# Output phase of the last FFN slot: scheduling of the residual tile loads and the finishing units for batches 4 to 6

A Trainium2 kernel in raw Bass, reviewed for correctness before it was run.

## The reference

~~~python
import numpy as np
import jax
import jax.numpy as jnp
def _softmax(x, axis=-1):
    return jax.nn.softmax(x, axis=axis)
def _gelu(x):
    return jax.nn.gelu(x, approximate=True)
def _silu(x):
    return jax.nn.silu(x)
def _sigmoid(x):
    return jax.nn.sigmoid(x)
def _layernorm(x, axis=-1, eps=1e-05):
    m = jnp.mean(x, axis=axis, keepdims=True)
    v = jnp.var(x, axis=axis, keepdims=True)
    return (x - m) / jnp.sqrt(v + eps)
def _scatter_add(tgt, idx, src, axis=0):
    return tgt.at[idx].add(src)
def _segment_sum(src, seg, n):
    return jax.ops.segment_sum(src, seg, n)
kernel_name = 'mk_xattn_ffn_d1_seqx_r2_4e2d91'
def setup_inputs(seed: int=0):
    np.random.seed(seed)
    _w = jnp.asarray
    def _rec_inputs():
        import jax
        import jax.numpy as jnp
        _rk = jax.random.key(seed)
        x = -0.000125 + 0.9999 * jax.random.normal(jax.random.fold_in(_rk, 1), (8, 512, 2048), jnp.float32)
        _lenS = 512 - jax.random.randint(jax.random.fold_in(_rk, 7), (8,), 0, max(1, 512 // 4) + 1, jnp.int32)
        _lenS2 = 512 - jax.random.randint(jax.random.fold_in(_rk, 8), (8,), 0, max(1, 512 // 4) + 1, jnp.int32)
        _ctx_4096P = jax.random.normal(jax.random.fold_in(_rk, 11), (8, 16, 2048), jnp.float32)
        _ctx_4096c = jax.random.dirichlet(jax.random.fold_in(_rk, 511), 0.3 * jnp.ones((16,), jnp.float32), (8, 512))
        _ctx_4096t = jnp.einsum('bsk,bkd->bsd', _ctx_4096c, _ctx_4096P)
        _ctx_4096t = _ctx_4096t * jax.lax.rsqrt(jnp.mean(jnp.square(_ctx_4096t)) + 1e-12) * 0.953939
        ctx_4096 = -1.52775e-05 + 0.999936 * (_ctx_4096t + 0.3 * jax.random.normal(jax.random.fold_in(_rk, 611), (8, 512, 2048), jnp.float32))
        return (x, ctx_4096)
    x, ctx_4096 = _rec_inputs()
    def _L0_xattn_setup():
        import jax, jax.numpy as jnp
        import numpy as np
        B, C, D = (8, 512, 2048)
        GROUPS = 8
        ATTN_SCALE = 1.0
        RESID = 1.0
        EPS = 1e-05
        key = jax.random.key(seed)
        ks = jax.random.split(key, 9)
        s = 1.0 / np.sqrt(C)
        return {'inp_q': jax.random.normal(ks[0], (B, C, D), jnp.float32), 'inp_k': jax.random.normal(ks[1], (B, C, D), jnp.float32), 'inp_v': jax.random.normal(ks[2], (B, C, D), jnp.float32), 'Wt': jax.random.normal(ks[3], (C, C), jnp.float32) * s, 'Wp': jax.random.normal(ks[4], (C, C), jnp.float32) * s, 'Wg': jax.random.normal(ks[5], (C, C), jnp.float32) * s, 'Wz': jax.random.normal(ks[6], (C, C // GROUPS), jnp.float32) * s, 'gn_w': jax.random.normal(ks[7], (C,), jnp.float32), 'gn_b': jax.random.normal(ks[8], (C,), jnp.float32)}
    _L0_xattn_all = _L0_xattn_setup()
    _L0_xattn_in = {k: v for k, v in _L0_xattn_all.items() if k in ('Wt', 'Wp', 'Wg', 'Wz', 'gn_w', 'gn_b')}
    del _L0_xattn_all
    def _L0_ffn_setup():
        import jax, jax.numpy as jnp
        import numpy as np
        B, L, H, Dh, M = (4, 1024, 16, 128, 512)
        D = H * Dh
        key = jax.random.key(seed)
        kx, ku, kd, kp = jax.random.split(key, 4)
        x = jax.random.normal(kx, (B, L, D), dtype=jnp.float32)
        up = jax.random.normal(ku, (H, Dh, M), dtype=jnp.float32)
        down = jax.random.normal(kd, (H, M, Dh), dtype=jnp.float32)
        perm = jax.random.permutation(kp, D)
        return {'x': x, 'up': up, 'down': down, 'perm': perm}
    _L0_ffn_all = _L0_ffn_setup()
    _L0_ffn_in = {k: v for k, v in _L0_ffn_all.items() if k in ('up', 'down', 'perm')}
    del _L0_ffn_all
    return {'x': x, 'ctx_4096': ctx_4096, 'L0_xattn_Wt': _L0_xattn_in['Wt'], 'L0_xattn_Wp': _L0_xattn_in['Wp'], 'L0_xattn_Wg': _L0_xattn_in['Wg'], 'L0_xattn_Wz': _L0_xattn_in['Wz'], 'L0_xattn_gn_w': _L0_xattn_in['gn_w'], 'L0_xattn_gn_b': _L0_xattn_in['gn_b'], 'L0_ffn_up': _L0_ffn_in['up'], 'L0_ffn_down': _L0_ffn_in['down'], 'L0_ffn_perm': _L0_ffn_in['perm']}
def reference(x, ctx_4096, L0_xattn_Wt, L0_xattn_Wp, L0_xattn_Wg, L0_xattn_Wz, L0_xattn_gn_w, L0_xattn_gn_b, L0_ffn_up, L0_ffn_down, L0_ffn_perm):
    import jax
    import jax.numpy as jnp
    def _L0_xattn_ref(inp_q, inp_k, inp_v, Wt, Wp, Wg, Wz, gn_w, gn_b):
        import jax, jax.numpy as jnp
        import numpy as np
        B, C, D = (8, 512, 2048)
        GROUPS = 8
        ATTN_SCALE = 1.0
        RESID = 1.0
        EPS = 1e-05
        residual = inp_v * RESID
        t = jnp.einsum('oc,bcd->bod', Wt, inp_v)
        p = jnp.einsum('oc,bcd->bod', Wp, inp_q)
        g = jnp.einsum('oc,bcd->bod', Wg, inp_k)
        b, c, d = t.shape
        cg = c // GROUPS
        tg = t.reshape(b, GROUPS, cg * d)
        pg = p.reshape(b, GROUPS, cg * d)
        gg = g.reshape(b, GROUPS, cg * d)
        att = jnp.sum(pg * gg, axis=-1, keepdims=True) * ATTN_SCALE
        x = (att * tg).reshape(b, c, d)
        xg = x.reshape(b, GROUPS, cg, d)
        Wzg = Wz.reshape(GROUPS, cg, cg)
        y = jnp.einsum('goi,bgid->bgod', Wzg, xg).reshape(b, c, d)
        yg = y.reshape(b, GROUPS, cg * d)
        mu = jnp.mean(yg, axis=-1, keepdims=True)
        var = jnp.var(yg, axis=-1, keepdims=True)
        yn = ((yg - mu) * jax.lax.rsqrt(var + EPS)).reshape(b, c, d)
        return yn * gn_w[None, :, None] + gn_b[None, :, None] + residual
    def _L0_ffn_ref(x, up, down, perm):
        import jax, jax.numpy as jnp
        import numpy as np
        B, L, H, Dh, M = (4, 1024, 16, 128, 512)
        D = H * Dh
        b, l, Dm = x.shape
        h, d = (up.shape[0], up.shape[1])
        unperm = jnp.argsort(perm)
        t = x.reshape(b * l, Dm)
        t = t[:, perm]
        t = t.reshape(b * l, h, d)
        t = jnp.einsum('bhd,hdm->bhm', t, up)
        t = jax.nn.gelu(t, approximate=False)
        t = jnp.einsum('bhm,hmd->bhd', t, down)
        t = t.reshape(b * l, h * d)
        t = t[:, unperm]
        out = t.reshape(b, l, Dm)
        return out
    x = x + _L0_xattn_ref(_layernorm(x, axis=-1), ctx_4096, ctx_4096, L0_xattn_Wt, L0_xattn_Wp, L0_xattn_Wg, L0_xattn_Wz, L0_xattn_gn_w, L0_xattn_gn_b)
    x = x + _L0_ffn_ref(_layernorm(x, axis=-1), L0_ffn_up, L0_ffn_down, L0_ffn_perm)
    return x
_drawn_inputs = setup_inputs
def setup_inputs(seed=0):
    import zlib
    import numpy as np
    out = dict(_drawn_inputs(seed))
    spreads = {}
    factors = {'L0_xattn_gn_b': 8.0}
    for name, (base, spread) in spreads.items():
        noise = np.random.default_rng([zlib.crc32(name.encode()), seed]).standard_normal(out[name].shape)
        drawn = base * np.exp(spread * noise) if base else spread * noise
        out[name] = jnp.asarray(drawn.astype(out[name].dtype))
    for name, factor in factors.items():
        out[name] = (out[name] * factor).astype(out[name].dtype)
    return out
~~~

## The kernel before

This version failed with a data race:

~~~text
RaceCondition: Single-core race (core 0)
WRITE(XR0) without proper synchronization with prior op WRITE(XR0) that updates s_xr0 to 528, but this WRITE only waited on s_xr0 >= 512. Both are SDMA packets (numbered per (queue, engine) ring, over the whole run, in the order their producers registered them): prior is packets on HWDGE queue of SP (qSPDynamicHW) engines 0,1,2,3,4,5,6,7,8,9,10,11,12,13,14,15 (#573 on engine 0); current is packets on HWDGE queue of SP (qSPDynamicHW) engines 0,1,2,3,4,5,6,7,8,9,10,11,12,13,14,15 (#578 on engine 0): same ring (engine 0), but no packet from #573 up to (not including) #578 carries DMB or WB, and a [cut]
Prior Instruction I-1481 :  SP DMACopy wait:S[s_x1_0]>=112 out=[dt.float32@XR0_set:[[512, 128], [1, 512]]] in=[dt.float32@x1_scratch_set+6291456:[[2048, 128], [1, 512]]] queue=qSPDynamicHW mode=Copy oob_is_err=True cce_op=AluOpType.bypass single_packet=False ant_dge_precooked=True  update:S[s_xr0]+=16
Current Instruction I-1493 :  SP DMACopy wait:S[s_x1_3]>=112 out=[dt.float32@XR0_set:[[512, 128], [1, 512]]] in=[dt.float32@x1_scratch_set+7077888:[[2048, 128], [1, 512]]] queue=qSPDynamicHW mode=Copy oob_is_err=True cce_op=AluOpType.bypass single_packet=False ant_dge_precooked=True  update:S[s_xr0]+=16
~~~

~~~python
from contextlib import ExitStack
import concourse.bass as bass
from concourse import mybir
F32 = mybir.dt.float32
F32R = mybir.dt.float32r
I32 = mybir.dt.int32
U32 = mybir.dt.uint32
ALU = mybir.AluOpType
ACT = mybir.ActivationFunctionType
B = 8
C = 512
D = 2048
P = 128
NT = C // P
W = 512
NQ = D // W
ND = D // P
M = 512
NM = M // P
EPS = 1e-5
LAG = 3
NC = 6
class Plan:
    def __init__(self, nc, ctx):
        self.nc, self.ctx = nc, ctx
        self.queue = {e: [] for e in ("pe", "act", "dve", "pool", "sp")}
        self.sems, self.count, self.seen = {}, {}, {}
        self.dma_sems = set()
    def sem(self, name):
        if name not in self.sems:
            self.sems[name] = self.ctx.enter_context(self.nc.semaphore("s_" + name))
            self.count[name] = 0
        return self.sems[name]
    def wait(self, e, *tokens):
        for t in tokens:
            if t is None:
                continue
            if isinstance(t, list):
                self.wait(e, *t)
                continue
            name, value = t
            if self.seen.get((e, name), 0) < value:
                self.seen[(e, name)] = value
                self.queue[e].append(lambda eng, s=self.sems[name], v=value: eng.wait_ge(s, v))
    def put(self, e, sem, make, waits=(), by=1):
        self.wait(e, *waits)
        s = self.sem(sem) if sem else None
        def run(eng):
            ins = make(eng)
            if s is not None:
                ins.then_inc(s, by)
        self.queue[e].append(run)
        if sem:
            self.count[sem] += by
            return (sem, self.count[sem])
        return None
    def dma(self, e, sem, out, in_, waits=()):
        self.dma_sems.add(sem)
        return self.put(e, sem, lambda eng: eng.dma_start(out, in_), waits, 16)
def build(nc, x, cx, Wt, WpT, Wg, WzT, gnw, gnb, up, down, perm, out):
    with ExitStack() as ctx:
        build_in(nc, ctx, x, cx, Wt, WpT, Wg, WzT, gnw, gnb, up, down, perm, out)
def build_in(nc, ctx, x, cx, Wt, WpT, Wg, WzT, gnw, gnb, up, down, perm, out):
    def sb(name, shape, dt=F32):
        return ctx.enter_context(nc.sbuf_tensor(name, shape, dt))
    def f(ap):
        return ap.bitcast(F32)
    pl = Plan(nc, ctx)
    put, dma, wait = pl.put, pl.dma, pl.wait
    bank = [ctx.enter_context(nc.psum_tensor(f"bank{k}", [P, 512], F32)) for k in range(8)]
    X = sb("X", [P, NT, D])
    Z = sb("Z", [P, NT, D])
    Ct = [sb(f"C{k}", [P, W]) for k in range(NC)]
    XL = [sb(f"XL{k}", [P, W]) for k in range(NT)]
    H8 = [sb(f"H{k}", [P, 512], F32R) for k in range(8)]
    T8 = [sb(f"T{k}", [P, 512], F32R) for k in range(8)]
    WCH = sb("WCH", [P, NT, C], F32R)
    WCL = sb("WCL", [P, NT, C], F32R)
    WP = sb("WP", [P, NT, C])
    WG = sb("WG", [P, NT, C])
    WR = sb("WR", [P, 2, 512])
    WH = [sb(f"WH{k}", [P, 2, 512], F32R) for k in range(2)]
    WL = [sb(f"WL{k}", [P, 2, 512], F32R) for k in range(2)]
    GR = [sb(f"GR{k}", [P, 512]) for k in range(3)]
    HR = [sb(f"HR{k}", [P, 512]) for k in range(3)]
    RB = sb("RB", [P, 4, 512])
    XR = [sb(f"XR{k}", [P, W]) for k in range(3)]
    OT = [sb(f"OT{k}", [P, 512]) for k in range(2)]
    XT = [sb(f"XT{k}", [P, 512]) for k in range(2)]
    ident = sb("ident", [P, P])
    avg = sb("avg", [P, P])
    perm_sb = sb("perm_sb", [P, ND], I32)
    gw = sb("gw", [P, NT])
    gb = sb("gb", [P, NT])
    half = sb("half", [P, NT])
    bn1 = sb("bn1", [P, NT, NQ * 6])
    bny = sb("bny", [P, NT, NQ * 6])
    bn2 = sb("bn2", [P, NT, NQ * 6])
    mv1 = sb("mv1", [P, NT, 2])
    mvy = sb("mvy", [P, NT, 2])
    mv2 = sb("mv2", [P, NT, 2])
    ve = sb("ve", [P, 3, NT])
    rs = sb("rs", [P, 3, NT])
    nm = sb("nm", [P, 2, NT])
    am = sb("am", [P, 2, NT])
    gm = sb("gm", [P, 2, NT])
    sm = sb("sm", [P, 6, NT])
    bc = sb("bc", [P, B, NT])
    ot_d = [nc.dram_tensor(f"ot_scratch{b}", [D, C], F32, kind="Internal") for b in range(B)]
    xg_d = [nc.dram_tensor(f"xg_scratch{b}", [D, C], F32, kind="Internal") for b in range(B)]
    x1_d = nc.dram_tensor("x1_scratch", [B, C, D], F32, kind="Internal")
    bank_free = [[] for _ in range(8)]
    C_free = [[] for _ in range(NC)]
    XL_free = [[] for _ in range(NT)]
    H8_free = [[] for _ in range(8)]
    T8_free = [[] for _ in range(8)]
    X_free = [[] for _ in range(NT)]
    Z_free = [[] for _ in range(NT)]
    WR_free, W_free = [[], []], [[[], []], [[], []]]
    GR_free = [[] for _ in range(3)]
    HR_free = [[] for _ in range(3)]
    RB_free = []
    XR_free = [[] for _ in range(3)]
    OT_free = [[] for _ in range(2)]
    XT_free = [[] for _ in range(2)]
    S = {}
    def setup():
        z = put("dve", "bd0", lambda e: e.memset(Z[:, 0, 1024:1536], 0.0))
        S["wt"] = [dma("sp", "wt", Z[:, :, 0:C], Wt.rearrange("(t p) c -> p t c", p=P))]
        for g in range(2 * NT):
            h = g % 2
            S["wt"].append(dma("sp", f"wz{g}", Z[64 * h:64 * h + 64, 0, 1024 + 64 * g:1088 + 64 * g], WzT[g], [z]))
        S["wp"] = dma("sp", "wp", WP[:], WpT.rearrange("(t p) o -> p t o", p=P))
        S["wg"] = dma("sp", "wg", WG[:], Wg.rearrange("(t p) o -> p t o", p=P))
        S["perm"] = dma("sp", "perm", perm_sb[:], perm)
        S["gw"] = dma("sp", "gw", gw[:], gnw)
        S["gb"] = dma("sp", "gb", gb[:], gnb)
    def constants():
        S["half"] = put("dve", "half", lambda e: e.memset(half[:], -0.5))
        z0 = put("pool", "id0", lambda e: e.memset(ident[:], 0.0))
        S["id"] = put("pool", "id", lambda e: e.affine_select(
            out=ident[:], in_=ident[:], compare_op=ALU.not_equal, fill=1.0, base=0,
            pattern=[[-1, P]], channel_multiplier=1), [z0])
        a0 = put("dve", "avg", lambda e: e.memset(avg[:], 0.0))
        put("dve", "avg", lambda e: e.memset(avg[0:64, 0:64], 1.0 / 64), [a0])
        S["avg"] = put("dve", "avg", lambda e: e.memset(avg[64:128, 64:128], 1.0 / 64))
    def fold():
        wait("pe", S["wt"])
        for ct in range(NT):
            bk = 6 + ct % 2
            wait("pe", bank_free[bk])
            for ot in range(NT):
                pe = put("pe", "wc" if ot == NT - 1 else None, lambda e, bk=bk, ct=ct, ot=ot: e.matmul(
                    bank[bk][:, ot * P:(ot + 1) * P], Z[:, ot, ct * P:(ct + 1) * P],
                    Z[:, 0, 1024 + ot * P:1024 + (ot + 1) * P], start=True, stop=True))
            a = put("act", "wch", lambda e, bk=bk, ct=ct: e.copy(WCH[:, ct, :], bank[bk][:]), [pe])
            S["wc"] = put("dve", "wcl", lambda e, bk=bk, ct=ct: e.tensor_tensor(
                WCL[:, ct, :], bank[bk][:], f(WCH[:, ct, :]), ALU.subtract), [a])
            S["wch"] = a
            bank_free[bk] = [S["wc"]]
        for ct in range(NT):
            Z_free[ct] = [pe]
    state = {}
    def load_x(i, ct):
        state["x", i, ct] = dma("sp", f"x{ct}", X[:, ct, :], x[i, ct * P:(ct + 1) * P, :], X_free[ct])
    def bn_x(i, ct, q):
        state["bn1", ct] = put("dve", "bn1", lambda e: e.bn_stats(
            bn1[:, ct, 6 * q:6 * q + 6], X[:, ct, q * W:(q + 1) * W]), [state["x", i, ct]])
    def norm_a(kind, ct, bn, mv, last, free):
        k = {"1": 0, "2": 1}[kind]
        t = put("dve", "mv" + kind, lambda e: e.bn_aggr(mv[:, ct, :], bn[:, ct, :]), [last, free])
        t1 = put("pool", "ve" + kind, lambda e: e.tensor_scalar(
            ve[:, k, ct:ct + 1], mv[:, ct, 1:2], EPS, None, ALU.add), [t])
        return put("pool", "rs" + kind, lambda e: e.tensor_tensor(
            rs[:, k, ct:ct + 1], ve[:, k, ct:ct + 1], half[:, 0:1], ALU.pow), [t1, S["half"]])
    def norm_b(kind, ct, mv, t2):
        k = {"1": 0, "2": 1}[kind]
        t3 = put("dve", "nm" + kind, lambda e: e.scalar_tensor_tensor(
            out=nm[:, k, ct:ct + 1], in0=mv[:, ct, 0:1], scalar=-1.0, in1=rs[:, k, ct:ct + 1],
            op0=ALU.mult, op1=ALU.mult), [t2])
        return [t2, t3]
    def norm_x_a(i, ct):
        state["n1", ct] = norm_a("1", ct, bn1, mv1, state["bn1", ct], state.get(("xln", ct)))
    def norm_x_b(i, ct):
        state["ln1", i, ct] = norm_b("1", ct, mv1, state["n1", ct])
    cslot = {}
    nload = [0]
    def load_c(i, q, ct):
        if (i, q, ct) in cslot or i >= B:
            return
        k = nload[0] % NC
        nload[0] += 1
        cslot[i, q, ct] = k
        state["c", i, q, ct] = dma("sp", f"c{k}", Ct[k][:], cx[i, ct * P:(ct + 1) * P, q * W:(q + 1) * W], C_free[k])
        C_free[k] = []
    def xln(i, q):
        for ct in range(NT):
            t = put("act", "xln", lambda e, ct=ct: e.activation(
                XL[ct][:], X[:, ct, q * W:(q + 1) * W], ACT.Identity, bias=nm[:, 0, ct:ct + 1],
                scale=rs[:, 0, ct:ct + 1]), [state["x", i, ct], state["ln1", i, ct], XL_free[ct]])
            XL_free[ct] = []
            state["xln", i, q, ct] = t
            state["xln", ct] = t
    def split_c(i, q, ct):
        k = cslot[i, q, ct]
        a = put("act", "chi", lambda e: e.copy(H8[ct][:], Ct[k][:]), [state["c", i, q, ct], H8_free[ct]])
        d = put("dve", "clo", lambda e: e.tensor_tensor(
            H8[4 + ct][:], Ct[k][:], f(H8[ct][:]), ALU.subtract), [a, H8_free[4 + ct]])
        state["cs", i, q, ct] = d
        C_free[k] += [a, d]
    def add_c(i, q, ct):
        k = cslot[i, q, ct]
        xs = X[:, ct, q * W:(q + 1) * W]
        d = put("dve", "xc", lambda e: e.tensor_tensor(xs, xs, Ct[k][:], ALU.add),
                [state["xln", i, q, ct], state["c", i, q, ct], state["bn1", ct]])
        state["xc", i, q, ct] = d
        C_free[k] += [d]
    def turn(i, n):
        q, dt = divmod(n, 4)
        s = 4 * (n % 2)
        pe = []
        for w in range(2):
            bk = 4 + w
            wait("pe", bank_free[bk], S["id"])
            for ct in range(NT):
                k = cslot[i, q, ct]
                src = XL[ct] if w == 0 else Ct[k]
                need = state["xln", i, q, ct] if w == 0 else state["c", i, q, ct]
                t = put("pe", "tr" if ct == NT - 1 else None,
                        lambda e, bk=bk, ct=ct, src=src: e.transpose(
                            bank[bk][:, ct * P:(ct + 1) * P], src[:, dt * P:(dt + 1) * P], ident[:]), [need])
            pe.append(t)
        for ct in range(NT):
            if dt == 3:
                XL_free[ct] = [pe[0]]
                C_free[cslot[i, q, ct]] += [pe[1]]
        for w in range(2):
            h, l, bk = s + 2 * w, s + 2 * w + 1, 4 + w
            a = put("act", "thi", lambda e, h=h, bk=bk: e.copy(T8[h][:], bank[bk][:]), [pe[w], T8_free[h]])
            d = put("dve", "tlo", lambda e, h=h, l=l, bk=bk: e.tensor_tensor(
                T8[l][:], bank[bk][:], f(T8[h][:]), ALU.subtract), [a, T8_free[l]])
            bank_free[bk] = [d]
            state["ts", n, w] = [a, d]
    def s_mm(i, n):
        s = 4 * (n % 2)
        xh, xl, ch, cl = T8[s:s + 4]
        wait("pe", state["ts", n, 0], state["ts", n, 1])
        for c1 in range(NT):
            if n == 0:
                wait("pe", bank_free[c1])
            cs = slice(c1 * P, (c1 + 1) * P)
            for j, (a, b_) in enumerate(((xl, ch), (xh, cl), (xh, ch))):
                t = put("pe", "smm" if j == 2 else None, lambda e, a=a, b_=b_, j=j, c1=c1, cs=cs: e.matmul(
                    bank[c1][:], a[:, cs], b_[:], start=(n == 0 and j == 0), stop=(n == ND - 1 and j == 2)))
            state["smm", c1] = t
        for k in range(s, s + 4):
            T8_free[k] = [t]
    def y_mm(i, q, ot):
        bk = 6 + ot % 2
        os_ = slice(ot * P, (ot + 1) * P)
        wait("pe", bank_free[bk], S["wc"], S["wch"])
        for ct in range(NT):
            wait("pe", state["cs", i, q, ct])
            for j, (a, b_) in enumerate(((WCL, 0), (WCH, 4), (WCH, 0))):
                t = put("pe", "ymm" if (ct, j) == (NT - 1, 2) else None,
                        lambda e, a=a, b_=b_, j=j, ct=ct: e.matmul(
                            bank[bk][:], a[:, ct, os_], H8[b_ + ct][:],
                            start=(ct == 0 and j == 0), stop=(ct == NT - 1 and j == 2)))
        zs = Z[:, ot, q * W:(q + 1) * W]
        a = put("act", "yev", lambda e: e.copy(zs, bank[bk][:]), [t, Z_free[ot]])
        bank_free[bk] = [a]
        state["bny"] = put("dve", "bny", lambda e: e.bn_stats(bny[:, ot, 6 * q:6 * q + 6], zs),
                           [a, state.get("bnyfree")])
        state["y", i, q, ot] = a
        for k in range(8):
            H8_free[k] = [t]
    def s_out(i):
        for c1 in range(NT):
            a = put("act", "sev", lambda e, c1=c1: e.copy(XL[c1][:], bank[c1][:]), [state["smm", c1], XL_free[c1]])
            bank_free[c1] = [a]
            XL_free[c1] = []
            state["s", c1] = a
    nx = [0]
    rb_at = {}
    nrb = [0]
    def load_o(b, q, late=False):
        if late:
            k = nrb[0] % NT
            nrb[0] += 1
            place, free, sem = X[:, k, :].rearrange("p (t c) -> p t c", t=4), X_free[k], f"rx{k}"
        else:
            place, free, sem = RB[:], RB_free, "rb"
        rb_at[b, q] = (place, free, dma("sp", sem, place, ot_d[b][q * W:(q + 1) * W, :].rearrange(
            "(t p) c -> p t c", p=P), [free, state["scattered", b]]))
    def load_xr(b, q, tt):
        k = nx[0] % 3
        nx[0] += 1
        state["xr", b, q, tt] = (k, dma("sp", f"xr{k}", XR[k][:], x1_d[b, tt * P:(tt + 1) * P, q * W:(q + 1) * W],
                                        [XR_free[k], state["x1st", b, tt]]))
    def out_unit(b, q, tt, bk):
        place, free, tok = rb_at[b, q]
        wait("pe", bank_free[bk], tok)
        for dt in range(4):
            t = put("pe", "otr" if dt == 3 else None, lambda e, dt=dt: e.transpose(
                bank[bk][:, dt * P:(dt + 1) * P], place[:, dt, tt * P:(tt + 1) * P], ident[:]))
        free[:] = [t]
        if b < B - 1:
            k, tok = state["xr", b, q, tt]
            dst, sem = XR[k][:], f"out{k}"
        else:
            tok, dst, sem = state["x1st", b, tt], Z[:, tt, q * W:(q + 1) * W], f"oz{tt}{q}"
        d = put("dve", "fin", lambda e: e.scalar_tensor_tensor(
            out=dst, in0=bank[bk][:], scalar=bc[:, b, tt:tt + 1], in1=dst, op0=ALU.add, op1=ALU.add),
            [t, tok, state["bc", b]])
        bank_free[bk] = [d]
        st = dma("sp" if b == B - 1 else "pool", sem, out[b, tt * P:(tt + 1) * P, q * W:(q + 1) * W], dst, [d])
        if b < B - 1:
            XR_free[k] = [st]
    def aggr_y(i):
        for ot in range(NT):
            t = put("dve", "mvy", lambda e, ot=ot: e.bn_aggr(mvy[:, ot, :], bny[:, ot, :]),
                    [state["bny"], state.get("mvyfree")])
        state["bnyfree"] = t
        state["mvy"] = put("dve", "mvy", lambda e: e.tensor_copy(am[:, 1, :], mvy[:, :, 0]), [t, state.get("amfree")])
    def v_mm(i, ot):
        bk = ot % 2
        wait("pe", bank_free[bk], S["wp"], *[state["s", c1] for c1 in range(NT)])
        for c1 in range(NT):
            t = put("pe", "vmm" if c1 == NT - 1 else None, lambda e, c1=c1: e.matmul(
                bank[bk][:], WP[:, c1, ot * P:(ot + 1) * P], XL[c1][:], start=(c1 == 0), stop=(c1 == NT - 1)))
        d = put("dve", "att", lambda e: e.tensor_tensor_reduce(
            out=bank[bk][:], in0=bank[bk][:], in1=WG[:, ot, :], scale=1.0, scalar=0.0, op0=ALU.mult, op1=ALU.add,
            accum_out=am[:, 0, ot:ot + 1]), [t, S["wg"], state.get("amfree")])
        bank_free[bk] = [d]
        state["att", ot] = d
        for c1 in range(NT):
            XL_free[c1] = [t]
    def g_mean(i):
        t = put("pe", "gmm", lambda e: e.matmul(
            bank[0][:, 0:8], avg[:], am[:].rearrange("p a b -> p (a b)"), start=True, stop=True),
            [bank_free[0], S["avg"], state["mvy"], *[state["att", o] for o in range(NT)]])
        state["amfree"] = t
        c = put("dve", "gst", lambda e: e.tensor_copy(gm[:].rearrange("p a b -> p (a b)"), bank[0][:, 0:8]),
                [t])
        bank_free[0] = [c]
        d = put("dve", "gst", lambda e: e.tensor_tensor(sm[:, 0, :], am[:, 1, :], gm[:, 1, :], ALU.subtract), [c])
        d = put("dve", "gst", lambda e: e.tensor_tensor(sm[:, 1, :], sm[:, 0, :], sm[:, 0, :], ALU.mult), [d])
        state["sq"] = put("dve", "gst", lambda e: e.tensor_tensor(
            sm[:, 2, :], sm[:, 1, :], mvy[:, :, 1], ALU.add), [d])
        state["mvyfree"] = state["sq"]
        state["att"] = put("dve", "gst", lambda e: e.tensor_scalar(
            sm[:, 3, :], gm[:, 0, :], 64.0, None, ALU.mult), [c])
    def g_var(i):
        t = put("pe", "gmm", lambda e: e.matmul(bank[1][:, 0:4], avg[:], sm[:, 2, :], start=True, stop=True),
                [bank_free[1], state["sq"]])
        d = put("dve", "gst", lambda e: e.tensor_tensor(sm[:, 4, :], bank[1][:, 0:4], sm[:, 3, :], ALU.mult),
                [t, state["att"]])
        bank_free[1] = [d]
        d = put("dve", "gst", lambda e: e.tensor_tensor(sm[:, 4, :], sm[:, 4, :], sm[:, 3, :], ALU.mult), [d])
        p = put("pool", "gpw", lambda e: e.tensor_scalar(ve[:, 2, :], sm[:, 4, :], EPS, None, ALU.add), [d])
        p = put("pool", "gpw", lambda e: e.tensor_tensor(rs[:, 2, :], ve[:, 2, :], half[:], ALU.pow), [p])
        d = put("dve", "gst", lambda e: e.tensor_tensor(sm[:, 0, :], rs[:, 2, :], sm[:, 3, :], ALU.mult), [p])
        d = put("dve", "gst", lambda e: e.tensor_tensor(sm[:, 5, :], sm[:, 0, :], gw[:], ALU.mult),
                [d, S["gw"], state.get("x1")])
        state["A"] = d
        d = put("dve", "gst", lambda e: e.tensor_tensor(sm[:, 1, :], gm[:, 1, :], sm[:, 5, :], ALU.mult), [d])
        state["bc", i] = put("dve", "gst", lambda e: e.tensor_tensor(
            bc[:, i, :], gb[:], sm[:, 1, :], ALU.subtract), [d, S["gb"]])
    def x1_piece(i, ct, q):
        zs, xs = Z[:, ct, q * W:(q + 1) * W], X[:, ct, q * W:(q + 1) * W]
        d = put("dve", "x1", lambda e: e.scalar_tensor_tensor(
            out=zs, in0=zs, scalar=sm[:, 5, ct:ct + 1], in1=xs, op0=ALU.mult, op1=ALU.add),
            [state["A"], state["y", i, q, ct], state["xc", i, q, ct]])
        state["x1"] = d
        X_free[ct] = [d]
        state["x1", i, ct, q] = d
    def bn_x1(i, ct, q):
        state["bn2", ct] = put("dve", "bn2", lambda e: e.bn_stats(
            bn2[:, ct, 6 * q:6 * q + 6], Z[:, ct, q * W:(q + 1) * W]), [state["x1", i, ct, q]])
        if q == NQ - 1:
            t = dma("pool", f"x1_{ct}", x1_d[i, ct * P:(ct + 1) * P, :], Z[:, ct, :], [state["x1", i, ct, q]])
            state["x1st", i, ct] = t
            Z_free[ct] = [t]
    def norm_x1_a(i, ct):
        state["n2", ct] = norm_a("2", ct, bn2, mv2, state["bn2", ct], state.get(("xln2", ct)))
    def norm_x1_b(i, ct):
        state["ln2", i, ct] = norm_b("2", ct, mv2, state["n2", ct])
    nxl, nxt = [0], [0]
    def xln2(i, ct, q):
        k = nxl[0] % NT
        nxl[0] += 1
        t = put("act", "xln2", lambda e: e.activation(
            XL[k][:], Z[:, ct, q * W:(q + 1) * W], ACT.Identity, bias=nm[:, 1, ct:ct + 1],
            scale=rs[:, 1, ct:ct + 1]), [state["ln2", i, ct], state["x1", i, ct, q], XL_free[k]])
        state["xln2", i, ct, q] = (k, t)
        state["xln2", ct] = t
    def turn2(i, ct, q):
        x, tok = state["xln2", i, ct, q]
        bk, k = nxt[0] % 2, nxt[0] % 2
        nxt[0] += 1
        wait("pe", bank_free[bk], tok)
        for dt in range(4):
            t = put("pe", "tr2" if dt == 3 else None, lambda e, dt=dt: e.transpose(
                bank[bk][:, dt * P:(dt + 1) * P], XL[x][:, dt * P:(dt + 1) * P], ident[:]))
        XL_free[x] = [t]
        a = put("act", "xtv", lambda e: e.copy(XT[k][:], bank[bk][:]), [t, XT_free[k]])
        bank_free[bk] = [a]
        XT_free[k] = [dma("sp", f"xt{k}", xg_d[i][q * W:(q + 1) * W, ct * P:(ct + 1) * P].rearrange(
            "(t p) c -> p t c", p=P), XT[k][:].rearrange("p (t c) -> p t c", t=4), [a])]
        if (ct, q) == (NT - 1, NQ - 1):
            state["turned", i] = XT_free[0] + XT_free[1]
    nw, nwl = [0, 0], [0]
    def load_w(h, j):
        src = up[h] if j == 0 else down[h].rearrange("(t p) d -> p t d", p=P)
        dst = WR[:, j, :] if j == 0 else WR[:, j, :].rearrange("p (t d) -> p t d", t=NM)
        state["wr", j] = dma("sp", f"wr{j}", dst, src, WR_free[j])
    def split_w(h, j):
        k = nw[j] % 2
        nw[j] += 1
        a = put("act", "whi", lambda e: e.copy(WH[k][:, j, :], WR[:, j, :]), [state["wr", j], W_free[k][j]])
        d = put("dve", "wlo", lambda e: e.tensor_tensor(WL[k][:, j, :], WR[:, j, :], f(WH[k][:, j, :]),
                                                        ALU.subtract), [a, W_free[k][j]])
        WR_free[j] = [d]
        state["w", k, j] = [a, d]
    ng, ngs = [0], [0]
    def gather(b, h):
        k = ng[0] % 3
        ng[0] += 1
        pl.dma_sems.add(f"gr{k}")
        state["g", b, h] = (k, put("pool", f"gr{k}", lambda e: e.indirect_dma_start(
            out=GR[k][:], out_offset=None, in_=xg_d[b][:, :],
            in_offset=bass.IndirectOffsetOnAxis(ap=perm_sb[:, h:h + 1].bitcast(U32), axis=0)),
            [GR_free[k], state["turned", b], S["perm"]], 16))
    def split_g(b, h):
        k, tok = state["g", b, h]
        s = 2 * (ngs[0] % 4)
        ngs[0] += 1
        a = put("act", "ghi", lambda e: e.copy(T8[s][:], GR[k][:]), [tok, T8_free[s]])
        d = put("dve", "glo", lambda e: e.tensor_tensor(T8[s + 1][:], GR[k][:], f(T8[s][:]), ALU.subtract),
                [a, T8_free[s + 1]])
        GR_free[k] = [d]
        state["gs", b, h] = (s, [a, d])
    nu, nd, na = [0], [0], [0]
    def up_mm(b, h, mt, wk):
        u = nu[0]
        nu[0] += 1
        bk, r, hr = 4 + u % 4, u % 4, u % 3
        s, gtok = state["gs", b, h]
        wait("pe", bank_free[bk], gtok, state["w", wk, 0])
        ms = slice(mt * P, (mt + 1) * P)
        for j, (a, g) in enumerate(((WL[wk], T8[s]), (WH[wk], T8[s + 1]), (WH[wk], T8[s]))):
            t = put("pe", "up" if j == 2 else None, lambda e, a=a, g=g, j=j: e.matmul(
                bank[bk][:], a[:, 0, ms], g[:], start=(j == 0), stop=(j == 2)))
        W_free[wk][0] = [t]
        if mt == NM - 1:
            T8_free[s] = [t]
            T8_free[s + 1] = [t]
        g = put("act", "gelu", lambda e: e.activation(HR[hr][:], bank[bk][:], ACT.Gelu), [t, HR_free[hr]])
        if HI_ACT[u % len(HI_ACT)]:
            hi = put("act", "hhi", lambda e: e.activation(H8[r][:], bank[bk][:], ACT.Gelu), [H8_free[r]])
            bank_free[bk] = [hi]
        else:
            bank_free[bk] = [g]
            hi = put("dve", "hhd", lambda e: e.tensor_copy(H8[r][:], HR[hr][:]), [g, H8_free[r]])
        lo = put("dve", "hlo", lambda e: e.tensor_tensor(H8[4 + r][:], HR[hr][:], f(H8[r][:]), ALU.subtract),
                 [g, hi, H8_free[4 + r]])
        HR_free[hr] = [hi, lo]
        return (b, h, mt, wk, r, [hi, lo])
    def down_mm(b, h, mt, wk, r, htok):
        if mt == 0:
            na[0] += 1
        bk, k = 2 + na[0] % 2, na[0] % 2
        if mt == 0:
            wait("pe", bank_free[bk])
        wait("pe", htok, state["w", wk, 1])
        ms = slice(mt * P, (mt + 1) * P)
        for j, (a, hh) in enumerate(((WL[wk], H8[r]), (WH[wk], H8[4 + r]), (WH[wk], H8[r]))):
            t = put("pe", "dn" if j == 2 else None, lambda e, a=a, hh=hh, j=j: e.matmul(
                bank[bk][:], a[:, 1, ms], hh[:], start=(mt == 0 and j == 0), stop=(mt == NM - 1 and j == 2)))
        H8_free[r] = [t]
        H8_free[4 + r] = [t]
        W_free[wk][1] = [t]
        if mt == NM - 1:
            a = put("act", "oev", lambda e: e.copy(OT[k][:], bank[bk][:]), [t, OT_free[k]])
            bank_free[bk] = [a]
            pl.dma_sems.add(f"sc{k}")
            OT_free[k] = [put("pool", f"sc{k}", lambda e: e.indirect_dma_start(
                out=ot_d[b][:, :], out_offset=bass.IndirectOffsetOnAxis(
                    ap=perm_sb[:, h:h + 1].bitcast(U32), axis=0),
                in_=OT[k][:], in_offset=None), [a, S["perm"]], 16)]
            if h == ND - 1:
                state["scattered", b] = OT_free[0] + OT_free[1]
    HI_ACT = (1, 1, 1, 0)
    def work(i):
        one = lambda b, hs: [(h, [b]) for h in hs]
        two = lambda b, hs: [(h, [b, b + 1]) for h in hs]
        if i == 1:
            return one(0, range(0, 8))
        if i == 2:
            return one(1, range(0, 8)) + two(0, range(8, 12))
        if i == 3:
            return two(0, range(12, 16))
        if 4 <= i < B:
            return two(i // 2 * 2 - 2, range(8 * (i % 2), 8 * (i % 2) + 8))
        if i == B:
            return two(B - 2, range(0, 8)) + one(B - 2, range(8, 16)) + one(B - 1, range(8, 16))
        return []
    def p1_start(i):
        xln(i, 0)
        for ct in range(NT):
            load_c(i, 0, ct)
    def o_load(b, q):
        if 0 <= b < B:
            load_o(b, q)
            for tt in range(3):
                load_xr(b, q, tt)
    def p1(i):
        turn(i, 0)
        b = i - 4
        ws = work(i)
        gs = [(b_, h) for h, bs in ws for b_ in bs]
        if b >= 0:
            o_load(b, 0)
        for q in range(NQ):
            for s in range(4):
                n = 4 * q + s
                if n + 1 < ND:
                    turn(i, n + 1)
                s_mm(i, n)
                if (i, n) == (0, 1):
                    fold()
                if s == 0:
                    for ct in range(NT):
                        split_c(i, q, ct)
                if s == 1:
                    for ct in range(NT):
                        add_c(i, q, ct)
                if s == 2:
                    for ct in range(NT):
                        nxt_q, nxt_i = (q + 1, i) if q + 1 < NQ else (0, i + 1)
                        if not (nxt_i != i and ct >= 2):
                            load_c(nxt_i, nxt_q, ct)
                    if q + 1 < NQ:
                        xln(i, q + 1)
                if b >= 0:
                    for tt in ((), (0, 1), (2,), (3,))[s]:
                        out_unit(b, q, tt, 6 + tt % 2)
                        if tt == 0:
                            load_xr(b, q, 3)
                if s == 3 and b >= 0 and q + 1 < NQ:
                    o_load(b, q + 1)
                if q == NQ - 1 and ws:
                    if s == 0:
                        load_w(ws[0][0], 0)
                        load_w(ws[0][0], 1)
                        gather(*gs[0])
                        gather(*gs[1])
                    if s == 1:
                        split_w(ws[0][0], 0)
                        split_w(ws[0][0], 1)
                    if s == 2:
                        load_w(ws[1][0], 0)
                        load_w(ws[1][0], 1)
                    if s == 3:
                        split_g(*gs[0])
                        gather(*gs[2])
                if n == ND - 1:
                    s_out(i)
                if s >= 2:
                    y_mm(i, q, 2 * (s - 2))
                    y_mm(i, q, 2 * (s - 2) + 1)
    def side_tasks(i):
        r = []
        if i < B:
            r.append((1, lambda: aggr_y(i)))
            for ot in range(NT):
                r.append((2 + 2 * ot, lambda ot=ot: v_mm(i, ot)))
            r.append((10, lambda: g_mean(i)))
            r.append((12, lambda: g_var(i)))
            for ct in range(NT):
                e = 12 + 2.4 * (4 * ct + 3)
                for q in range(NQ):
                    u = 12 + 2.4 * (4 * ct + q)
                    r.append((u, lambda ct=ct, q=q: x1_piece(i, ct, q)))
                    r.append((u + 1, lambda ct=ct, q=q: bn_x1(i, ct, q)))
                    r.append((e + 3.5 + 2 * q, lambda ct=ct, q=q: xln2(i, ct, q)))
                    r.append((e + 5 + 2 * q, lambda ct=ct, q=q: turn2(i, ct, q)))
                    if i + 1 < B:
                        r.append((e + 7 + 2 * q, lambda ct=ct, q=q: bn_x(i + 1, ct, q)))
                if i + 1 < B:
                    r.append((e + 0.5, lambda ct=ct: load_x(i + 1, ct)))
                    r.append((e + 13.8, lambda ct=ct: norm_x_a(i + 1, ct)))
                    r.append((e + 14.8, lambda ct=ct: norm_x_b(i + 1, ct)))
                r.append((e + 1.5, lambda ct=ct: norm_x1_a(i, ct)))
                r.append((e + 2.8, lambda ct=ct: norm_x1_b(i, ct)))
        return r
    def late_tasks():
        r = []
        def chunk(b, q, u, du):
            r.append((u, lambda: load_o(b, q, True)))
            for tt in range(4):
                if b < B - 1:
                    r.append((u + 1 + du * tt / 4, lambda tt=tt: load_xr(b, q, tt)))
                r.append((u + 8 + du * tt / 4, lambda tt=tt: out_unit(b, q, tt, tt % 2)))
        for q in range(NQ):
            chunk(4, q, 1 + 12 * q, 12)
            chunk(5, q, 49 + 12 * q, 12)
            chunk(6, q, 98.5 + 7 * q, 7)
        return r
    def fslot(i):
        tasks = sorted(side_tasks(i) if i < B else late_tasks(), key=lambda t: t[0])
        ws = work(i)
        gs = [(b, h) for h, bs in ws for b in bs]
        pend = []
        g = 0
        for w, (h, bs) in enumerate(ws):
            wk = state["wk"]
            state["wk"] = 1 - wk
            for j, b in enumerate(bs):
                for mt in range(NM):
                    u = 4 * g + mt
                    while tasks and tasks[0][0] <= u:
                        tasks.pop(0)[1]()
                    pend.append(up_mm(b, h, mt, wk))
                    if mt == 0:
                        if g + 1 < len(gs):
                            split_g(*gs[g + 1])
                        if g + 3 < len(gs):
                            gather(*gs[g + 3])
                    if len(pend) > LAG:
                        down_mm(*pend.pop(0))
                    if j == 0 and mt in (1, 3) and w + 1 < len(ws):
                        split_w(ws[w + 1][0], mt // 2)
                        if w + 2 < len(ws):
                            load_w(ws[w + 2][0], mt // 2)
                g += 1
        if i == B:
            for a in pend:
                down_mm(*a)
            for _, t in tasks:
                t()
            for q in range(NQ):
                load_o(B - 1, q, True)
            for q in range(NQ):
                for tt in range(4):
                    out_unit(B - 1, q, tt, 4 + (4 * q + tt) % 4)
            return
        for _, t in tasks:
            t()
        if i + 1 < B:
            p1_start(i + 1)
        for a in pend:
            down_mm(*a)
    state["wk"] = 0
    constants()
    for ct in range(NT):
        load_x(0, ct)
    for ct in range(NT):
        load_c(0, 0, ct)
    setup()
    for ct in range(NT):
        for q in range(NQ):
            bn_x(0, ct, q)
        norm_x_a(0, ct)
        norm_x_b(0, ct)
    p1_start(0)
    for i in range(B):
        p1(i)
        fslot(i)
        if i == B - 1:
            ws = work(B)
            gs = [(b, h) for h, bs in ws for b in bs]
            for j in range(2):
                load_w(ws[0][0], j)
            for g in gs[:3]:
                gather(*g)
            for j in range(2):
                split_w(ws[0][0], j)
                load_w(ws[1][0], j)
            split_g(*gs[0])
    fslot(B)
    for name in sorted(pl.dma_sems):
        wait("sp", (name, pl.count[name]))
    block = ctx.enter_context(nc.Block())
    def run(name, eng):
        for fn in pl.queue[name]:
            fn(eng)
    @block.sync
    def _(e):
        run("sp", e)
    @block.tensor
    def _(e):
        run("pe", e)
    @block.scalar
    def _(e):
        run("act", e)
    @block.vector
    def _(e):
        run("dve", e)
    @block.gpsimd
    def _(e):
        run("pool", e)
def kernel(x, ctx_4096, L0_xattn_Wt, L0_xattn_Wp, L0_xattn_Wg, L0_xattn_Wz, L0_xattn_gn_w, L0_xattn_gn_b,
           L0_ffn_up, L0_ffn_down, L0_ffn_perm):
    import numpy as np
    import concourse.bacc as bacc
    from concourse.bass_utils import run_bass_kernel_spmd
    ins = {
        "x": x, "cx": ctx_4096, "Wt": L0_xattn_Wt, "WpT": np.asarray(L0_xattn_Wp).T, "Wg": L0_xattn_Wg,
        "WzT": np.asarray(L0_xattn_Wz).reshape(8, 64, 64).transpose(0, 2, 1),
        "gnw": np.asarray(L0_xattn_gn_w).reshape(4, 128).T, "gnb": np.asarray(L0_xattn_gn_b).reshape(4, 128).T,
        "up": L0_ffn_up, "down": L0_ffn_down, "perm": np.asarray(L0_ffn_perm).reshape(16, 128).T,
    }
    nc = bacc.Bacc("TRN2", target_bir_lowering=False, num_devices=1)
    arrays, args = {}, []
    for name, a in ins.items():
        a = np.ascontiguousarray(a)
        arrays["in_" + name] = a
        args.append(nc.dram_tensor("in_" + name, a.shape, mybir.dt.from_np(a.dtype), kind="ExternalInput").ap())
    args.append(nc.dram_tensor("out_0", (8, 512, 2048), F32, kind="ExternalOutput").ap())
    build(nc, *args)
    r = run_bass_kernel_spmd(nc, [arrays], core_ids=[0])
    return r.results[0]["out_0"]
~~~

## The change

The late task list writes out batches 4, 5 and 6 while the last FFN work runs. It now builds one flat list of 48 finishing units in time order. Three residual tiles are loaded in advance, and each unit then finishes its tile and starts the load for the unit three places later. The lookahead thus equals the three `XR` buffers whatever the spacing of the units, and chunk loads and unit times keep their earlier pace.

~~~diff
--- before.py
+++ after.py
@@ -595,18 +595,21 @@
                 r.append((e + 2.8, lambda ct=ct: norm_x1_b(i, ct)))
         return r
     def late_tasks():
         r = []
-        def chunk(b, q, u, du):
-            r.append((u, lambda: load_o(b, q, True)))
-            for tt in range(4):
-                if b < B - 1:
-                    r.append((u + 1 + du * tt / 4, lambda tt=tt: load_xr(b, q, tt)))
-                r.append((u + 8 + du * tt / 4, lambda tt=tt: out_unit(b, q, tt, tt % 2)))
-        for q in range(NQ):
-            chunk(4, q, 1 + 12 * q, 12)
-            chunk(5, q, 49 + 12 * q, 12)
-            chunk(6, q, 98.5 + 7 * q, 7)
+        units = []
+        for b, u0, du in ((4, 1, 12), (5, 49, 12), (6, 98.5, 7)):
+            for q in range(NQ):
+                r.append((u0 + du * q, lambda b=b, q=q: load_o(b, q, True)))
+                units += [(u0 + du * (q + tt / 4) + 7, b, q, tt) for tt in range(4)]
+        def unit(n):
+            if n >= 0:
+                out_unit(*units[n][1:], n % 2)
+            if n + 3 < len(units):
+                load_xr(*units[n + 3][1:])
+        r.append((0, lambda: [unit(n) for n in (-3, -2, -1)]))
+        for n in range(len(units)):
+            r.append((units[n][0], lambda n=n: unit(n)))
         return r
     def fslot(i):
         tasks = sorted(side_tasks(i) if i < B else late_tasks(), key=lambda t: t[0])
         ws = work(i)
~~~

## The check

The check is the build for the chip, then a run in the instruction-level simulator with its race detector on. The run must end, and the outputs must be finite and agree with the reference within bounds. The ways it can end:

A. it passes
B. a data race: two accesses to the same memory (SBUF, PSUM or DRAM) that nothing orders, a PSUM bank conflict among them
C. a semaphore race: a wait that different increments can meet, or an increment or clear that is not ordered with a wait and can change what the wait sees
D. deadlock or hang: instructions wait on each other for ever, whether the build finds the cycle, the simulator stops, or the run times out
E. NaN or inf turns up in an output or on the way
F. wrong values: finite, but they differ from the reference by more than the check allows
G. a read of memory that was never written or still holds another tile's data, or an access out of bounds
H. the build refuses the kernel: no space, an operand or instruction that the hardware rules do not allow, or a check of the builder such as low-precision accumulation
I. the chip stops the program with an error

## The review, before the run

**XR slots, the place that raced before.** The old list emitted each `load_xr` 7 time steps ahead of its `out_unit`. At `du = 12` units are 3 steps apart, so at most three tiles were outstanding. At `du = 7` they are 1.75 apart, so four loads preceded the first use. The reported pair, (6,0,0) and (6,0,3), fits this.

Now `unit(n)` calls `out_unit` for n, then `load_xr(*units[n + 3][1:])`. The 64 loads in `p1` leave `nx` at 64, so unit 0 takes slot 1 and units n and n+3 share a slot. `out_unit` sets `XR_free[k] = [st]` before the next load reads it. The chain is load, `fin` (waits `tok`), store (waits `d`), next load (waits `out{k}`). The same chain already serves `p1`. The three starting loads wait on stores from batch 3, whose tiles are all consumed.

**Order of the list.** Unit times are 8 to 53 for batch 4, 56 to 101 for batch 5 and 105.5 to 131.75 for batch 6. They strictly increase, so the sort keeps list order and slot order matches use order. The time-0 task runs first. The default arguments `b=b, q=q` and `n=n` bind correctly.

**Chunk slots in X.** `load_o(..., True)` takes `X[:, k, :]` with four slots. Chunk j+4 reuses chunk j's slot. Chunk 0's last unit is at 17 and chunk 4 loads at 49. Chunk 4's last unit is at 65 and chunk 8 loads at 98.5. Chunk 7's last unit is at 101 and chunk 11 loads at 119.5. The batch 7 loads come after every listed task. `free[:] = [t]` edits the shared list in place, so each reload sees the last transpose. At (6,1) the load and unit (6,0,0) tie at 105.5; they use different chunks.

**Scatter before load.** Batch 6, h = 15 is group 23, last `up_mm` at u = 95. With `LAG = 3` its `down_mm` is emitted at u = 98. `load_o(6, 0)` at 98.5 runs at u = 99, so `state["scattered", 6]` exists. It holds the latest token of both `sc` semaphores. Each is serial because `oev` waits on `OT_free[k]`.

**PSUM.** Late units use banks `n % 2`, equal to the old `tt % 2`. FFN up uses banks 4 to 7 and down uses 2 and 3. The final batch uses 4 to 7 and waits on `bank_free`, set by the last Gelu read. No bank is shared without a wait.

**Batch 7 tail, which deserves the least trust.** The old run stopped before it. `fin` overwrites Z in place. It waits on `x1st` for the x1 store, and on a transpose that follows the gather, FFN and scatter, hence every `xln2` read. Each `oz{tt}{q}` semaphore is used once. The last SP waits cover every DMA semaphore.

**Deadlock.** `put` turns tokens into waits when it is called, so a wait names only work emitted earlier. Queues run in emission order, so no cycle can form. SP may stall on `out{k}` ahead of a weight load, which costs time only.

**Semaphore races.** `xr{k}`, `out{k}` and `rx{k}` each have one transfer in flight, because each reuse waits for its consumer.

**Missing state.** Every `state["xr", ...]` is made three units before use, `rb_at` is set about seven steps before the unit, and all `x1st` tokens for batches 4 to 6 exist. There is no KeyError and no unwritten read.

**FFN remainder.** For single-batch weights, `split_w(..., 1)` at mt = 3 follows the last `down_mm` of the previous weight, emitted at mt = 2. GR slots are freed by `split_g` before `gather(g+3)`.

**Numerics.** The change leaves arithmetic alone. Leaving `bc` out of the stored x1 is valid because layernorm removes a per-row constant; `fin` adds it back. The gather and scatter by `perm` match the reference. The hi/lo float32r products drop only the low-by-low term. The old run never reached the comparison, so some value risk remains.

**Build.** There are no new tensors, semaphores or instruction kinds.

Chances: A 88%, B 4%, C 1%, D 1%, E 1%, F 3%, G 1%, H 0.5%, I 0.5%.

Forecast: A

## The result

The version passed the check.

## Why

**The XR ring.** The failing run fixes what went wrong before. Offset 6291456 is batch 6, row tile 0, and 7077888 lies 384 rows of 2048 further, which is row tile 3. The 64 loads in `p1` and 32 for batches 4 and 5 make (6,0,0) load number 96 from zero. That is slot 0 and its 33rd load, and 33 × 16 = 528 is the value in the report.

In the old list the first four batch 6 loads stood at 99.5, 101.25, 103 and 104.75, and the first unit at 106.5. The fourth load took slot 0 before `out_unit` had put the store into `XR_free[0]`, so its wait list was out of date. At a pitch of 12 the units are 3 apart and the lead of 7 covers only three loads.

The new code counts units instead of time. `unit(n)` runs `out_unit(*units[n][1:], n % 2)` and then `load_xr(*units[n + 3][1:])`. Three starting calls load units 0, 1 and 2. Slots go round modulo 3, so the load for unit n+3 meets the slot that unit n has just left, with `XR_free[k] = [st]` already set. The load waits for the store, the store for `fin`, and `fin` for the earlier load. Swapping the two calls, or looking ahead four, would bring the same stale wait back (not run).

**Sort order.** The ring needs units to run in list order. Their times run 8 to 53, 56 to 101 and 105.5 to 131.75, so the sort leaves them alone. FFN steps end at u = 127. The three units after that run in `for _, t in tasks: t()`, so none is lost.

**Scatter before load.** (6, 15) is group 23, steps 92 to 95. With `LAG = 3` its last `down_mm` is emitted at step 98, and `load_o(6, 0)` at 98.5 runs at the start of step 99. A start of 98 would run before that `down_mm` and look up `state["scattered", 6]` too early, a KeyError (not run). The margin is one step.

**Chunk slots.** Late chunks rotate over the four tiles of `X`. The closest reuse among batches 4 to 6 is chunk 11, loaded at 119.5, over chunk 7, whose last unit is at 101. `free[:] = [t]` changes the list that `X_free[k]` also names. Rebinding `free` there would leave the old token, so the reload's own wait would no longer cover the transposes (not run).

**Banks and the tail.** Units use banks 0 and 1 and wait on `bank_free[bk]`. Batch 7 finishes in `Z` in place, behind `x1st` and a transpose that follows its scatter.

**No cycle.** `put` names only tokens already issued and every queue keeps emission order, so a wait points backwards.

**What is not settled.** The pass shows that nothing unordered was reported and that values lie within bounds. It gives neither the error margin nor the run time. The old run gave no comparison of values, so the two versions cannot be compared on numbers.

## On a chip

No chip run is shown. The reuse of `XR` rests on waits for full multiples of 16 with one transfer in flight per semaphore, which matches what the Trainium skill (DMA: Bandwidth & Descriptors) asks for on the chip. Whether the table-based Gelu and the float32r splits come as close on silicon as in the simulator is left open, and nothing shown answers it.

## The review in hindsight

The review was right, and the deciding step was its reading of the ring. It explained the old failure first: "At `du = 7` they are 1.75 apart, so four loads preceded the first use." It then showed that in the new code "unit 0 takes slot 1", with n and n+3 sharing a slot, and that `XR_free[k] = [st]` is set before the next load reads it. That closes the reported pair by an up-to-date wait rather than by spacing.

The second useful step was to check that unit times strictly increase. Without that, a sorted task list could run units in another order than `units` and the slot argument would fail.

It also placed `load_o(6, 0)` against the last `down_mm` of batch 6 by counting groups and the lag, at u = 99 against u = 98. It did not say how thin that one-step margin is.

It put the least trust in the batch 7 tail, which the earlier run had not reached. The pass bears out the ordering it found there. No real flaw in the argument appears.

## What to carry to other kernels

When loads ahead are placed by time and buffers by a counter, compute the number of loads outstanding at every pitch the schedule uses; the failing run broke where the pitch fell from 12 to 7. Tie the lookahead to the buffer count by unit index, with the release recorded before the next load asks for it. When waits are built from a list of last users, check that the list is up to date at the moment of emission, since a stale entry yields a wait that can be met too early. Then check that any sort keeps the order the ring assumes.
